# A change to a kernel

A Trainium2 kernel in raw Bass. Each change is traced through the code before it is run; then its result is given, and at the end why.

## The inputs

The reference program's inputs, by name, type and shape:

~~~text
x: float32 [8, 512, 512]
ctx_1024: float32 [8, 512, 512]
mask_1x1xSxS2_ik0: int32 [1, 1, 512, 512]
L0_xattn_wq: float32 [512, 512]
L0_xattn_wk: float32 [512, 64]
L0_xattn_wv: float32 [512, 64]
L0_xattn_wo: float32 [512, 512]
L0_ffn_Wr: float32 [512, 8]
L0_ffn_Wg: float32 [8, 512, 256]
L0_ffn_Wu: float32 [8, 512, 256]
L0_ffn_Wd: float32 [8, 256, 512]
L0_ffn_Sg: float32 [512, 512]
L0_ffn_Su: float32 [512, 512]
L0_ffn_Sd: float32 [512, 512]
L0_ffn_expert_bias: float32 [8]
~~~

## The kernel

This version passes the check below. Parts that the changes do not touch are left out, as marked.

~~~python
import math
from contextlib import ExitStack
import numpy as np
import concourse.bass as bass
from concourse import mybir
F32, F32R, I32, U32 = mybir.dt.float32, mybir.dt.float32r, mybir.dt.int32, mybir.dt.uint32
ALU = mybir.AluOpType
ACT = mybir.ActivationFunctionType
P = 128
B, L, D = 8, 512, 512
TOKENS = B * L
TILES = TOKENS // P
TT = L // P
DC = D // P
H, KVH, DK = 16, 2, 32
REP = H // KVH
KV = KVH * DK
GH = P // DK
HG = H // GH
Q_SLOTS = GH + 2
AHEAD = 6
DOUBLED = (1, 1, 0, 0)
OUT_STEPS = ((0, 4, 5),)
DVE_EVACUATES = ((1,), (0, 1), (0, 2), (1, 3), (2,), (), (1,), (3,), (1, 3), (), (0, 3), (0, 1, 3), (0, 1, 3), (), (0, 2), (3,))
PE_AT = {
    1: (('out', -1),), 6: (('kv', 0),), 8: (('q', 0), ('inverse', -1)), 10: (('spread', -1),), 11: (('q', 1),), 13: (('q', 2),), 14: (('q', 3),),
    16: (('qT', 2),), 17: (('out', 0),), 19: (('q', 4),), 20: (('q', 5), ('q', 6), ('q', 7)), 22: (('kv', 1),), 23: (('q', 8), ('q', 9)),
    24: (('inverse', 0),), 25: (('q', 10),), 26: (('q', 11), ('spread', 0)), 28: (('kT', 0),), 29: (('q', 12), ('q', 13)), 31: (('q', 14),),
    32: (('q', 15), ('qT', 3)), 33: (('out', 1),), 35: (('kT', 1),), 36: (('wo', 0),), 37: (('wo', 1),), 38: (('wo', 2),), 39: (('kv', 2),),
    40: (('inverse', 1),), 41: (('wo', 3),), 42: (('spread', 1),), 43: (('wo', 4),), 45: (('wo', 5), ('kv', 3)),
    47: (('wo', 6), ('wo', 7), ('qT', 4)), 49: (('kT', 2), ('out', 2)), 50: (('wo', 8),), 51: (('wo', 9), ('kT', 3)), 53: (('wo', 10),),
    55: (('wo', 11),), 56: (('inverse', 2),), 57: (('wo', 12),), 58: (('spread', 2),), 59: (('wo', 13),), 61: (('wo', 14),), 62: (('wo', 15),),
    63: (('qT', 5),),
}
ACT_AT = {
    6: (('xT', 0),), 16: (('inverse', -1),), 20: (('spread', -1),), 30: (('xT', 1), ('att_hi', -1)), 32: (('qT', 2),), 41: (('xT', 2),),
    48: (('inverse', 0),), 52: (('xT', 3), ('spread', 0)), 62: (('att_hi', 0),), 66: (('qT', 3),), 80: (('inverse', 1),), 84: (('spread', 1),),
    94: (('qT', 4), ('att_hi', 1)), 112: (('inverse', 2),), 116: (('spread', 2),), 126: (('qT', 5), ('att_hi', 2)),
}
DVE_AT = {
    1: (('stats', 0), ('moments', 0)), 6: (('kv', 0),), 8: (('stats', 1),), 9: (('moments', 1),), 13: (('att', -1),),
    15: (('inverse', 0), ('q', 0), ('stats', 2)), 17: (('q_low', 2), ('moments', 2)), 20: (('q', 1),), 23: (('stats', 3), ('kv', 1), ('moments', 3)),
    26: (('q', 2),), 28: (('kT', 0),), 29: (('att', 0),), 31: (('inverse', 1),), 32: (('q', 3), ('q_low', 3)), 36: (('kT', 1),), 39: (('kv', 2),),
    41: (('add', 0),), 45: (('att', 1),), 46: (('kv', 3),), 47: (('inverse', 2), ('add', 1)), 48: (('q_low', 4),), 49: (('kT', 2),), 51: (('kT', 3),),
    55: (('add', 2),), 61: (('att', 2),), 62: (('add', 3),), 63: (('inverse', 3), ('q_low', 5)),
# ... lines 46 to 57 left out
POOL_AT = {
    0: (('root', 0), ('x_low', 0)), 6: (('piece', 0),), 11: (('root', 1),), 12: (('piece', 1),), 15: (('x_low', 1), ('low', -1)),
    17: (('qsum', 0), ('k', 0)), 18: (('piece', 2),), 20: (('root', 2),), 21: (('x_low', 2),), 22: (('qsum', 1), ('piece', 3)),
    23: (('x_low', 3), ('qsum', 2)), 26: (('piece', 4),), 31: (('root', 3), ('low', 0)), 32: (('piece', 5),), 34: (('qsum', 3),), 38: (('k', 1),),
# ... lines 62 to 64 left out
ATTENTION_PLACES = {
    "xT_in": 135168, "ones": 212032, "x_in": 0, "ctx_in": 4096, "xT_hi": 8192, "xT_lo": 10240, "q_sin": 14336, "qT_hi": 16384, "qT_lo": 18432, "k_stack": 20480,
    "v": 22528, "wq_hi": 24576, "wq_lo": 32768, "q": 40960, "probs": 57344, "attT_hi": 73728, "inverseT": 88064, "spread": 90112, "att": 92160,
    "rope_q": 94208, "rope_k": 95232, "ident_r": 96256, "pick_raw": 96768, "pick": 97280, "probsT": 98304, "bias": 139264, "kT": 147456,
    "q_stack": 155648, "x_res": 167936, "wo_hi": 172032, "wo_lo": 180224, "attT_lo": 188416, "w_raw": 209984, "w_hi": 203776, "w_lo": 204800,
# ... lines 70 to 78 left out
BLOCK = TT * P
# ... lines 80 to 86 left out
MASKED = 2.0 ** 100
# ... lines 88 to 114 left out
def attention_phase(nc, ctx, psum, k, x_rows, xT_rows, ctx_rows, mask, wq, wk, wv, wo, x2_rows, wg, wu, wd, halves):
# ... lines 116 to 130 left out
    bias = sb("bias", [P, TT, L])
    wq_hi, wq_lo = sb("wq_hi", [P, DC, D], F32R), sb("wq_lo", [P, DC, D], F32R)
# ... lines 133 to 135 left out
    xT_in, ones = sb("xT_in", [P, 2, D]), sb("ones", [P, P])
    stats, moments, rstd = sb("stats", [P, 6]), sb("moments", [P, 2]), sb("rstd", [P, TT])
    xT_hi, xT_lo = sb("xT_hi", [P, D], F32R), sb("xT_lo", [P, D], F32R)
    q_sin = sb("q_sin", [P, D])
# ... lines 140 to 143 left out
    k_stack = sb("k_stack", [P, 2, KVH, 4, DK], F32R)
    kT = sb("kT", [P, 2, KVH, L], F32R)
# ... lines 146 to 153 left out
    probsT = sb("probsT", [P, TT * GH + sum(DOUBLED), L])
    att = sb("att", [P, L])
    attT_hi, attT_lo = sb("attT_hi", [P, 2 * HG - 1, L], F32R), sb("attT_lo", [P, 2 * HG - 1, L], F32R)
# ... lines 157 to 159 left out
    names = "const_in kv_in ident_in wo_in mask_in wq_rounded wo_rounded wo_split weights_split consts_ready half_ready bias_ready "
    names += "stats_ready aggregated moments_ready rstd_ready mean_filled wq_centred xT_rounded "
    names += "xT_split q_filled q_rotated kv_filled kv_read kT_filled kT_ready "
    names += "qT_filled qT_rounded qT_split inverse_filled inverseT_ready spread_filled spread_ready wo_filled x2_ready "
    names += "q_added k_added k_rounded k_split k_ready "
# ... lines 165 to 167 left out
    x_loaded, xT_loaded, ctx_loaded, res_loaded, stored = (
        [ctx.enter_context(nc.semaphore(f"a_{n}{i}")) for i in range(2)] for n in ("x_in", "xT_in", "ctx_in", "x_res", "stored"))
    wq_in, w_in = ([ctx.enter_context(nc.semaphore(f"a_{n}{i}")) for i in range(2)] for n in ("wq_in", "w_in"))
    stacked = [ctx.enter_context(nc.semaphore(f"a_stacked{i}")) for i in range(GH)]
    def there(part, kind, i):
        if kind in ("inverse", "spread", "out", "att", "att_hi", "low"):
            return part in ("middle", "last") or part == "first" and i >= 0 or part == "end" and i < 0 and kind != "out"
        if kind in ("qT", "q_low"):
            return part in ("first", "middle") or part == "last" and i < HG
        if kind in ("wo", "add", "residual", "store"):
            return part in ("middle", "last")
        if kind == "stack":
            return part in ("first", "middle") or part == "last" and i[0] < HG
        if kind in ("probs", "piece", "load", "save"):
            return part in ("first", "middle", "last")
        return part in ("first", "middle")
    def stages(part, table, at):
        return [(kind, i) for kind, i in table.get(at, ()) if there(part, kind, i)]
    def group_done(part, h):
        g = h // GH - 1
        return None if part == "first" and g < 0 else g
    start = []
    for t in range(TT):
# ... lines 191 to 198 stand in the diff
             "spread": (HG, 0, "spread_ready"), "wo": (TT, -1, "x2_ready")}
    def upto(b, kind, i):
        per, ahead, _ = KINDS[kind]
        return b * per + (ahead * per + i + 1)
    RINGED = ("kv", "kT", "qT", "inverse", "spread")
# ... lines 204 to 208 left out
    def ring_bank(part, kind, i):
        return RING[(start.index((kind, i)) + 2 if part == "start" else line.index((kind, i))) % len(RING)]
    def t_bank(h, t):
        return ring_bank("middle", "probs", TT * h + t)
    def product_bank(part, t):
        return (PRODUCT, OUT, 0, 1)[t] if part == "start" else (PRODUCT, TURN)[t % 2] if part == "end" else PRODUCT
    def in_bank_before(part, at):
        back = 0
        while True:
            at -= len(RING)
            if at < 0:
                at, back = at + len(line), back + 1
                if part == "first":
                    return [e for e in start if ring_bank("start", *e) == RING[at % len(RING)]][-1], back
# ... lines 223 to 235 left out
    def turned(h, t, tiles, c):
        at = [ring(h, i) for i in range(t, t + tiles)]
        step = at[1] - at[0] if tiles > 1 else 1
        if all(b - a == step for a, b in zip(at, at[1:])):
            return probsT[:, at[0]:at[-1] + 1:step, P * c:P * (c + 1)]
        apart = at[2] - at[0]
        pairs = probsT[:, at[0]:at[0] + 2 * apart].rearrange("p (a b) l -> p a b l", a=2)
# ... lines 243 to 248 stand in the diff
        if not isinstance(count, int) or count > 0:
            eng.wait_ge(signal, count)
    def bodies(eng, body):
        body("start", -1, 1)
        body("first", 0, 0)
        for i in range((B - 2) // 2):
            body("middle", 2 * i + 1, 1)
            body("middle", 2 * i + 2, 0)
        body("last", B - 1, 1)
        body("end", B, 0)
# ... lines 259 to 267 stand in the diff
            wait_count(sp, s["kv_filled"], b * TT + (TT + t - 1))
            sp.dma_start(ctx_in[:, t % 2], ctx_rows[b * TT + (TT + t)]).then_inc(ctx_loaded[t % 2], 16)
        def load_first(b):
            for t in range(2):
                load_x(b, t)
# ... lines 273 to 282 left out
        def stack(b, i, j):
            if j == 0:
                sp.wait_ge(s["qT_rounded"], upto(b, "qT", i))
                sp.wait_ge(s["qT_split"], upto(b, "qT", i))
# ... lines 287 to 301 left out
                sp.dma_start(half_rows[b, n // PARTS, n % PARTS, i], part[:].bitcast(F32)).then_inc(s["w_stored"], 16)
        def body(part, b, par, more=True):
            if part == "start":
                for dst, src in ((ident, k["ident"]), (pick_raw, k["pick"])):
                    sp.dma_start(dst[:], src).then_inc(s["ident_in"], 16)
                for c in range(DC):
# ... lines 308 to 317 stand in the diff
                sp.wait_ge(s["qT_rounded"], 1)
                copy_queries(0, 0)
                copy_queries(0, 1)
                sp.wait_ge(s["qT_split"], 1)
                copy_queries(0, 2)
# ... lines 323 to 336 left out
            for u in range(H * TT):
                if part == "last" and u in (29, 41, 42, 58):
                    next(following)
                for kind, i in stages(part, SP_AT, u):
                    if kind == "x" and (more or i < TT):
                        load_x(b, i)
# ... lines 343 to 364 left out
    def on_gpsimd(pool, following):
        def inverse_root(b, t):
            pool.wait_ge(s["moments_ready"], upto(b, "xT", t))
            alone(pool, s["passed"])
            wait_count(pool, s["q_rotated"], upto(b, "q", t) - TT)
            nc.gpsimd.tensor_tensor(rstd[:, t:t + 1], moments[:, 1:2], half[:], ALU.pow).then_inc(s["rstd_ready"], 1)
        def x_low(b, t):
            pool.wait_ge(s["xT_rounded"], upto(b, "xT", t))
            nc.gpsimd.tensor_tensor(xT_lo[:], xT_in[:, t % 2], xT_hi[:].bitcast(F32), ALU.subtract).then_inc(s["xT_split"], 1)
        def finish_k(b, t):
            n = upto(b, "kv", t)
            pool.wait_ge(s["kv_read"], n)
            nc.gpsimd.tensor_tensor(k_rot[:], k_cos[:], k_sin[:], ALU.add).then_inc(s["k_added"], 1)
            kr = k_rot[:].rearrange("p (h d) -> p h d", h=KVH)
            pool.wait_ge(s["k_added"], n)
            alone(pool, s["passed"])
            wait_count(pool, s["kT_ready"], n - 2)
# ... lines 382 to 384 left out
            nc.gpsimd.tensor_tensor(k_stack[:, t % 2, :, 1], kr, k_stack[:, t % 2, :, 0].bitcast(F32), ALU.subtract).then_inc(s["k_split"], 1)
# ... lines 386 to 388 left out
        def finish_q(b, par, t):
            pool.wait_ge(s["q_rotated"], upto(b, "q", t))
            nc.gpsimd.tensor_tensor(q[:, 1 - par, t], q[:, 1 - par, t], q_sin[:], ALU.add).then_inc(s["q_added"], 1)
        def output_low(b, par, g):
            at = att_slot(par, g)
            pool.wait_ge(s["att_rounded"], upto(b, "spread", g))
            nc.gpsimd.tensor_tensor(attT_lo[:, at], att[:], attT_hi[:, at].bitcast(F32), ALU.subtract).then_inc(s["att_split"], 1)
        def split_wo(par):
# ... lines 397 to 400 left out
            nc.gpsimd.tensor_tensor(wo_lo[:], q[:, 1 - par], wo_hi[:].bitcast(F32), ALU.subtract).then_inc(s["wo_split"], 1)
        def split_piece(b, n):
# ... lines 403 to 406 left out
            nc.gpsimd.tensor_copy(w_hi[:], w_raw[:, n % 2]).then_inc(s["w_rounded"], 1)
            pool.wait_ge(s["w_rounded"], b * PIECES + (n + 1))
            nc.gpsimd.tensor_tensor(w_lo[:], w_raw[:, n % 2], w_hi[:].bitcast(F32), ALU.subtract).then_inc(s["w_ready"], 1)
        def body(part, b, par):
            if part == "start":
                nc.gpsimd.memset(ones[:], 1.0 / D).then_inc(s["half_ready"], 1)
                nc.gpsimd.memset(half[:], -0.5).then_inc(s["half_ready"], 1)
# ... lines 414 to 427 stand in the diff
                output_low(b - 1, 1 - par, HG - 2)
                output_low(b, par, -1)
                split_piece(b - 1, PIECES - 1)
                return
            if part == "first":
                split_wo(par)
            for u in range(H * TT):
                if part == "last" and u in (38, 50, 51):
                    next(following)
                for kind, i in stages(part, POOL_AT, u):
                    if part == "last" and (kind, i) in (("low", HG - 2), ("piece", PIECES - 1)):
                        continue
                    if kind == "root":
                        inverse_root(b, i)
                    elif kind == "x_low":
                        x_low(b, i)
                    elif kind == "k":
                        finish_k(b, i)
                    elif kind == "qsum":
                        finish_q(b, par, i)
                    elif kind == "low":
                        output_low(b, par, i)
                    elif kind == "piece":
                        split_piece(b, i)
        bodies(pool, body)
# ... lines 453 to 466 stand in the diff
        def copy_spread(part, b, g):
            act.wait_ge(s["spread_filled"], upto(b, "spread", g))
            wait_count(act, s["att_ready"], upto(b, "spread", g - 1))
            nc.scalar.activation(spread[:], psum[:, ring_bank(part, "spread", g)], ACT.Copy).then_inc(s["spread_ready"], 1)
        def exp(b, h, t):
            act.wait_ge(s["low_ready"], b * (H * TT) + (TT * h + t + 1))
            if h % GH == 0 and t == 0:
                wait_count(act, s["inverse_ready"], b * HG + (h // GH - 1))
            nc.scalar.activation(probs[:, h % 2, t], probs[:, h % 2, t], ACT.Exp, bias=low[:, h % H, t:t + 1], scale=-1.0,
                                 accum_out=total[:, h // GH % 2, t, h % GH:h % GH + 1]).then_inc(s["probs_ready"], 1)
        def evacuate(b, h, t):
            if evacuated_by_act(h, t):
                act.wait_ge(s["t_filled"], b * (H * TT) + (TT * h + t + 1))
                nc.scalar.activation(probsT[:, ring(h, t)], psum[:, t_bank(h, t)], ACT.Copy).then_inc(s["t_freed_act"], 1)
# ... lines 481 to 483 left out
        def output_high(b, par, g):
            at = att_slot(par, g)
            act.wait_ge(s["att_ready"], upto(b, "spread", g))
            nc.scalar.activation(attT_hi[:, at], att[:], ACT.Copy).then_inc(s["att_rounded"], 1)
        def beside(part, b, par, at):
            for kind, i in stages(part, ACT_AT, at):
                if kind == "xT":
                    turned_x(part, b, i)
                if kind == "qT":
# ... lines 493 to 497 left out
                if kind == "att_hi":
                    output_high(b, par, i)
        def body(part, b, par):
            if part == "start":
                act.dma_start(wkv[:, :, 0:KV], wk.rearrange("(c p) n -> p c n", p=P)).then_inc(s["kv_in"], 16)
# ... lines 503 to 516 stand in the diff
                    act.dma_start(q_stack[DK * r:DK * (r + 1), j].bitcast(F32), part_of[DK * j:DK * (j + 1)].bitcast(F32)).then_inc(stacked[j], 16)
                for t in range(TT):
                    exp(b, H, t)
                exp(b, H + 1, 0)
                exp(b, H + 1, 1)
                turned_q(part, b, HG + 1)
# ... lines 523 to 537 left out
    def on_tensor(pe, following):
# ... lines 539 to 548 left out
        def in_ring(part, b, kind, i):
# ... lines 550 to 556 left out
            return psum[:, ring_bank(part, kind, i)]
# ... lines 558 to 573 left out
        def turn_k(part, b, t):
            pe.wait_ge(s["k_ready"], upto(b, "kT", t))
            out = in_ring(part, b, "kT", t)
            for i in range(KVH):
                last = nc.tensor.transpose(out[:, P * i:P * (i + 1)].bitcast(F32R), k_stack[:, t % 2, i].rearrange("p r d -> p (r d)"), ident_r[:])
            last.then_inc(s["kT_filled"], 1)
        def turn_q(part, b, par, i):
            batch, g = (par, i) if i < HG else (1 - par, i - HG)
            if g == 0:
                pe.wait_ge(s["q_added"], upto(b, "q", TT - 1))
            four(in_ring(part, b, "qT", i), lambda t: q[:, batch, t, P * g:P * (g + 1)], ident).then_inc(s["qT_filled"], 1)
# ... lines 585 to 593 left out
        def product(out, left_hi, left_lo, right_hi, right_lo, c):
            nc.tensor.matmul(out, left_hi, right_hi[:, c], start=(c == 0), stop=False)
            nc.tensor.matmul(out, left_hi, right_lo[:, c], start=False, stop=False)
            return nc.tensor.matmul(out, left_lo, right_hi[:, c], start=False, stop=(c == DC - 1))
        def project_q(part, b, t, c):
            if c == 0:
                pe.wait_ge(s["xT_rounded"], upto(b, "xT", t))
                pe.wait_ge(s["xT_split"], upto(b, "xT", t))
                if t > 0 and part != "start":
                    pe.wait_ge(s["q_rotated"], upto(b, "q", t - 1))
                elif part == "first":
# ... lines 605 to 611 stand in the diff
            bank = product_bank(part, t)
            if c == 0:
                if t == 0:
                    pe.wait_ge(s["wo_split"], 1)
                    pe.wait_ge(s["att_split"], upto(b, "spread", -1))
                    if part == "middle":
                        pe.wait_ge(s["q_rotated"], upto(b, "q", TT - 1))
# ... lines 619 to 625 left out
            last = product(psum[:, bank], attT_hi[:, at, P * t:P * (t + 1)], attT_lo[:, at, P * t:P * (t + 1)], wo_hi, wo_lo, c)
            if c == DC - 1:
                last.then_inc(s["wo_filled"], 1)
        def scores(b, par, h, t):
            batch, at = (par, h) if h < H else (1 - par, h - H)
            if t == 0:
                pe.wait_ge(stacked[h % GH], b * (64 * HG) + 64 * (h // GH + 1))
                if at == 0:
                    pe.wait_ge(s["kT_ready"], upto(b, "kT", TT - 1))
            wait_count(pe, s["low_ready"], b * (H * TT) + (TT * h + t - 1))
            nc.tensor.matmul(psum[:, t % 2], q_stack[:, stack_slot(h), P * t:P * (t + 1)], kT[:, batch, at // REP], start=True, stop=True).then_inc(s["s_filled"], 1)
# ... lines 637 to 640 left out
        def weighted(b, par, g, t, tiles, between=None):
# ... lines 642 to 646 left out
            batch, at = (par, g) if g >= 0 else (1 - par, g + HG)
# ... lines 648 to 656 left out
        def beside(part, b, par, u):
            for kind, i in stages(part, PE_AT, u):
                if kind == "kv":
                    project_kv(part, b, i)
                if kind == "kT":
                    turn_k(part, b, i)
                if kind == "qT":
                    turn_q(part, b, par, i)
# ... lines 665 to 676 left out
        def body(part, b, par):
            if part == "start":
                mean_of_weights()
                pe.wait_ge(s["kv_in"], 32)
                for t in range(TT):
                    project_kv(part, b, t)
                    for c in range(DC):
# ... lines 684 to 691 stand in the diff
                scores(b, par, H + 1, 0)
                scores(b, par, H + 1, 1)
                turn_q(part, b, par, HG + 1)
                return
            if part == "end":
                turn_inverse(part, b, -1)
                for t, tiles, after in OUT_STEPS:
                    if TT * (GH * HG - 1) + after >= H * TT:
# ... lines 700 to 711 left out
            if part == "first":
                pe.wait_ge(s["q_rotated"], upto(b, "q", TT - 1))
# ... lines 714 to 716 left out
    def on_vector(dve, following):
        def stats_of(b, t):
            n = upto(b, "xT", t)
            dve.wait_ge(x_loaded[t % 2], b * 32 + (48 + 16 * (t // 2)))
            nc.vector.bn_stats(stats[:], x_in[:, t % 2]).then_inc(s["stats_ready"], 1)
        def moments_of(b, t):
            n = upto(b, "xT", t)
            dve.wait_ge(s["stats_ready"], n)
            alone(dve, s["passed"])
            wait_count(dve, s["rstd_ready"], n - 1)
            alone(dve, s["passed"])
# ... lines 728 to 733 stand in the diff
        def times(out, src, table, scale):
            if scale is None:
                return nc.vector.tensor_tensor(out, src, table, ALU.mult)
            return nc.vector.scalar_tensor_tensor(out, src, scale, table, ALU.mult, ALU.mult)
        def rotate(src, table, t, heads, cos_part, sin_part, scale=None):
# ... lines 739 to 745 left out
        def projected_kv(part, b, par, t):
# ... lines 747 to 749 left out
            kv = psum[:, ring_bank(part, "kv", t)]
            rotate(kv[:, 0:KV], rope_k, t, KVH, k_cos[:], k_sin[:])
            nc.vector.tensor_copy(v[:, 1 - par, t], kv[:, KV:2 * KV]).then_inc(s["kv_read"], 1)
        def projected_q(part, b, par, t):
            n = upto(b, "q", t)
            dve.wait_ge(s["q_filled"], n)
            wait_count(dve, s["q_added"], n - 1)
            if part == "first" and t == 0:
                dve.wait_ge(s["wo_split"], 1)
            dve.wait_ge(s["rstd_ready"], upto(b, "xT", t))
            rotate(psum[:, product_bank(part, t)], rope_q, t, H, q[:, 1 - par, t], q_sin[:], rstd[:, t:t + 1]).then_inc(s["q_rotated"], 1)
        def turned_k(part, b, par, t):
            dve.wait_ge(s["kT_filled"], upto(b, "kT", t))
            nc.vector.tensor_copy(kT[:, 1 - par, :, P * t:P * (t + 1)],
                                  psum[:, ring_bank(part, "kT", t), 0:KVH * P].rearrange("p (h t) -> p h t", h=KVH)).then_inc(s["kT_ready"], 1)
        def lowest(b, h, t):
            dve.wait_ge(s["s_filled"], b * (H * TT) + (TT * h + t + 1))
            alone(dve, s["passed"])
            nc.vector.tensor_tensor_reduce(probs[:, h % 2, t], psum[:, t % 2], bias[:, t], 1.0, HUGE, ALU.add, ALU.min,
                                           low[:, h % H, t:t + 1]).then_inc(s["low_ready"], 1)
        def evacuate(b, h, t):
            if not evacuated_by_act(h, t):
                dve.wait_ge(s["t_filled"], b * (H * TT) + (TT * h + t + 1))
                nc.vector.tensor_copy(probsT[:, ring(h, t)], psum[:, t_bank(h, t)]).then_inc(s["t_freed_vec"], 1)
        def invert(b, g):
            n = b * (2 * HG) + 2 * (g + 1)
# ... lines 776 to 780 left out
            nc.vector.tensor_tensor(inverse_hl[:, :, 1], inverse[:], inverse_hl[:, :, 0].bitcast(F32), ALU.subtract).then_inc(s["inverse_ready"], 1)
        def scale(b, g):
# ... lines 783 to 786 left out
            nc.vector.tensor_tensor(att[:], psum[:, OUT], spread[:], ALU.mult).then_inc(s["att_ready"], 1)
        def add_residual(part, b, t):
            bank = product_bank(part, t)
            dve.wait_ge(s["wo_filled"], upto(b, "wo", t))
            dve.wait_ge(res_loaded[t % 2], b * 32 + (16 * (t // 2) - 16))
            nc.vector.tensor_tensor(x_res[:, t % 2], psum[:, bank], x_res[:, t % 2], ALU.add).then_inc(s["x2_ready"], 1)
        def beside(part, b, par, u):
            for kind, i in stages(part, DVE_AT, u):
                if kind == "stats":
                    stats_of(b, i)
                if kind == "moments":
                    moments_of(b, i)
                if kind == "q_low":
                    q_low(part, b, i)
                if kind == "kv":
                    projected_kv(part, b, par, i)
                if kind == "kT":
                    turned_k(part, b, par, i)
# ... lines 805 to 810 left out
                if kind == "add":
                    add_residual(part, b, i)
        def body(part, b, par):
            if part == "start":
                dve.wait_ge(s["ident_in"], 32)
                nc.vector.tensor_copy(ident_r[:], ident[:]).then_inc(s["consts_ready"], 1)
                nc.vector.tensor_copy(pick[:], pick_raw[:]).then_inc(s["consts_ready"], 1)
                nc.vector.tensor_scalar(inverseT[:].rearrange("p (t n) -> p t n", t=TT), ident[:].unsqueeze(1).broadcast_to([P, TT, P]), 0.0, None, ALU.mult).then_inc(s["consts_ready"], 1)
                dve.wait_ge(s["mean_filled"], 1)
                for c in range(DC):
                    nc.vector.tensor_tensor(probs[:, 0, c], probs[:, 0, c], psum[:, 1], ALU.subtract).then_inc(s["wq_centred"], 1)
# ... lines 822 to 845 stand in the diff
                lowest(b, H + 1, 1)
                q_low(part, b, HG + 1)
                return
            if part == "end":
                next(following)
# ... lines 851 to 863 left out
def ffn_phase(nc, ctx, psum, attention, k, x2_rows, xn_rows, out_rows, xn_all, out_all, wr, sg, su, sd, expert_bias, pairs, halves, tile_table):
# ... lines 865 to 878 left out
    (sg_hi, sg_lo), (su_hi, su_lo), (sd_hi, sd_lo) = (
        [put(f"{n}_{part}", [P, DC, D], F32R, at=base + SLOT + MATRIX * (2 * i + q)) for q, part in enumerate(("hi", "lo"))]
# ... lines 881 to 883 left out
    hT_hi, hT_lo = (put(f"hT_{part}", [P, FS // P, BLOCK], F32R, at=slot3 + 16 * BLOCK + MATRIX * q) for q, part in enumerate(("hi", "lo")))
    turned = where[0]
    xT = put("xT", [P, DC, BLOCK])
# ... lines 887 to 893 left out
    unused = put("unused", [P, SLOTS // P, 2], I32)
    table_row = put("table_row", [1, COLUMNS * P], I32)
    pairs_sb = put("pairs_sb", [P, VISITS, 2], I32)
# ... lines 897 to 905 left out
    token, slot, pair = put("token", [P, TT]), put("slot", [P, 2, TT, 2], I32), put("pair", [P, 2, TT, 2, 2], I32)
    counts_i, n_tiles, ends = put("counts_i", [P, 2, E], I32), put("n_tiles", [P, 2, E]), put("ends", [P, 2, 2, E])
    before, table_f, table = put("before", [P, 2, E]), put("table_f", [P, COLUMNS]), put("table", [P, COLUMNS], I32)
# ... lines 909 to 913 left out
    names += "moments_ready rstd_ready xn_ready xT_filled xT_copied xT_rounded xT_split gate_filled squashed gated up_filled hid_ready h_rounded h_split down_filled acc_ready "
# ... lines 915 to 928 left out
    def on_sync(sp):
        def load_x(j, t):
            sp.dma_start(x_in[:, TT * (j % 2) + t], x2_rows[TT * j + t]).then_inc(x_loaded[TT * (j % 2) + t], 16)
        def reload_x(j, t):
            if j < BLOCKS:
                sp.wait_ge(acc_stored[t], 16 * (j - 1))
                load_x(j, t)
# ... lines 936 to 945 left out
        sp.wait_ge(attention["q_filled"], TILES)
        sp.wait_ge(attention["kv_filled"], TILES)
        sp.wait_ge(attention["q_added"], TILES)
# ... lines 949 to 956 left out
        for j in range(2):
            for t in range(TT):
                load_x(j, t)
# ... lines 960 to 1017 left out
    def on_gpsimd(pool):
        def inverse_root(n):
            pool.wait_ge(s["moments_ready"], n + 1)
            nc.gpsimd.tensor_tensor(rstd[:, n % 2:n % 2 + 1], moments[:, n % 2, 1:2], half[:], ALU.pow).then_inc(s["rstd_ready"], 1)
# ... lines 1022 to 1034 left out
        def round_weights(hi, i):
            pool.wait_ge(s[f"raw_in{i}"], 16)
            alone(pool, s["passed"])
            for c in range(DC):
                last = nc.gpsimd.tensor_copy(hi[:, c], raw[:, i, c])
            last.then_inc(s["rounded"], 1)
        def split_weights(lo, hi, i):
            pool.wait_ge(s["rounded"], i + 1)
            for c in range(DC):
                last = nc.gpsimd.tensor_tensor(lo[:, c], raw[:, i, c], hi[:, c].bitcast(F32), ALU.subtract)
# ... lines 1045 to 1047 left out
        pool.wait_ge(attention["q_filled"], TILES)
# ... lines 1049 to 1051 left out
        pool.wait_ge(attention["qT_filled"], HG * (B - 1))
        round_weights(su_hi, 1)
        yield
        pool.wait_ge(attention["qT_filled"], HG * B)
        split_weights(su_lo, su_hi, 1)
        yield
        inverse_root(0)
        inverse_root(1)
        inverse_root(2)
        yield
        inverse_root(3)
# ... lines 1063 to 1066 left out
        for c in range(DC):
            last = nc.gpsimd.tensor_tensor(sd_lo[:, c], raw[:, 2, c], sd_hi[:, c].bitcast(F32), ALU.subtract)
        last.then_inc(s["sd_split"], 1)
        inverse_root(TT)
        for i in range(2):
            pool.wait_ge(attention["stored"][i], 16 + 16 * TILES // 2)
        for j in range(BLOCKS - 1):
            if j > 0:
                for t in range(TT):
                    inverse_root(TT * (j + 1) + t)
# ... lines 1077 to 1079 left out
            else:
                for t in range(1, TT):
                    inverse_root(TT + t)
# ... lines 1083 to 1100 left out
        def give(n):
# ... lines 1102 to 1113 left out
            pool.indirect_dma_start(out=out_all, out_offset=bass.IndirectOffsetOnAxis(ap=pairs_sb[:, n, 0:1], axis=0), in_=y[:, n % Y_SLOTS], in_offset=None,
                                    bounds_check=TOKENS - 1, oob_is_err=False, compute_op=ALU.add).then_inc(added[n % 2], 16)
# ... lines 1116 to 1123 left out
    def on_scalar(act):
        def load_raw(src, i):
            act.dma_start(raw[:, i], src.rearrange("(c p) n -> p c n", p=P)).then_inc(s[f"raw_in{i}"], 16)
        def round_weights(hi, i):
            act.wait_ge(s[f"raw_in{i}"], 16)
            nc.scalar.activation(hi[:], raw[:, i], ACT.Copy).then_inc(s["rounded"], 1)
        def x_copy(n):
            j, t = n // TT, n % TT
            act.wait_ge(s["xT_filled"], n + 1)
            if t == 0 and j > 0:
                act.wait_ge(s["part_filled"], j)
                act.wait_ge(s["xT_split"], TT * j)
            nc.scalar.activation(xT[:, :, P * t:P * (t + 1)], psum[:, XT + n % 2].rearrange("p (c k) -> p c k", c=DC), ACT.Copy).then_inc(s["xT_copied"], 1)
        def x_high(n):
# ... lines 1138 to 1141 left out
            nc.scalar.activation(xT_half[:, j % 2, 0, :, P * t:P * (t + 1)], xT[:, :, P * t:P * (t + 1)], ACT.Copy).then_inc(s["xT_rounded"], 1)
# ... lines 1143 to 1148 left out
        def h_high(j, f):
# ... lines 1150 to 1153 left out
            nc.scalar.activation(hT_hi[:, f], hidden[:, n % 2], ACT.Copy).then_inc(s["h_rounded"], 1)
        def copy_part(j):
# ... lines 1156 to 1158 left out
            nc.scalar.activation(part_sb[:], psum[:, VOTES], ACT.Copy).then_inc(s["part_copied"], 1)
# ... lines 1160 to 1163 left out
        act.wait_ge(attention["out_filled"], HG * B)
        for j in range(GH):
            act.wait_ge(attention["stacked"][j], 64 * HG * B)
# ... lines 1167 to 1188 left out
        def v_x_high(n):
# ... lines 1190 to 1192 left out
            nc.scalar.activation(vT_hi[:, n % 2], psum[:, XT + n % 2], ACT.Copy).then_inc(s["v_xT_rounded"], 1)
# ... lines 1194 to 1198 left out
        def v_hidden_high(n):
# ... lines 1200 to 1202 left out
            nc.scalar.activation(vhT_hi[:, n % 2], psum[:, HT + n % 2, 0:F], ACT.Copy).then_inc(s["v_hT_rounded"], 1)
        def weigh(n):
# ... lines 1205 to 1207 left out
            nc.scalar.activation(y[:, n % Y_SLOTS], psum[:, DOWN + n % 2], ACT.Copy, scale=pairs_sb[:, n, 1:2].bitcast(F32)).then_inc(s["v_y_ready"], 1)
# ... lines 1209 to 1218 left out
    def on_tensor(pe):
# ... lines 1220 to 1230 left out
        def across(j, f, out, hi, lo):
            for c in range(DC):
                mm = three(out, hi[:, c, P * f:P * (f + 1)], lo[:, c, P * f:P * (f + 1)], xT_half[:, j % 2, 0, c], xT_half[:, j % 2, 1, c], c == 0, c == DC - 1)
            return mm
        def gate(j, f):
            if f == 0:
                pe.wait_ge(s["xT_rounded"], TT * (j + 1))
                pe.wait_ge(s["xT_split"], TT * (j + 1))
# ... lines 1239 to 1255 left out
        def votes(j):
# ... lines 1257 to 1259 left out
            for c in range(DC):
                mm = nc.tensor.matmul(psum[32 * c:32 * (c + 1), VOTES], router[:, c], xT[:, c], start=True, stop=True)
# ... lines 1262 to 1374 left out
    def on_vector(dve):
# ... lines 1376 to 1380 left out
        def moments_of(n):
            dve.wait_ge(x_loaded[n % (2 * TT)], 16 * (n // (2 * TT) + 1))
            then(nc.vector.bn_stats(stats[:], x_in[:, n % (2 * TT)]))
            then(nc.vector.bn_aggr(moments[:, n % 2], stats[:]))
            nc.vector.tensor_scalar(moments[:, n % 2, 1:2], moments[:, n % 2, 1:2], EPS, None, ALU.add).then_inc(s["moments_ready"], 1)
        def normalise(n):
# ... lines 1387 to 1390 left out
            nc.vector.tensor_scalar(xn[:, n % XN_SLOTS], x_in[:, n % (2 * TT)], moments[:, n % 2, 0:1], rstd[:, n % 2:n % 2 + 1],
                                    ALU.subtract, ALU.mult).then_inc(s["xn_ready"], 1)
        def x_low(n):
            j, t = n // TT, n % TT
            dve.wait_ge(s["xT_rounded"], n + 1)
            nc.vector.tensor_tensor(xT_half[:, j % 2, 1, :, P * t:P * (t + 1)], xT[:, :, P * t:P * (t + 1)],
                                    xT_half[:, j % 2, 0, :, P * t:P * (t + 1)].bitcast(F32), ALU.subtract).then_inc(s["xT_split"], 1)
        def gated(j, f):
            n = TT * j + f
            dve.wait_ge(s["squashed"], n + 1)
            nc.vector.scalar_tensor_tensor(act_half[:, n % 2], act_half[:, n % 2], 1.0, psum[:, GATE], ALU.add, ALU.mult).then_inc(s["gated"], 1)
        def make_hidden(j, f):
# ... lines 1403 to 1407 left out
            nc.vector.scalar_tensor_tensor(hidden[:, n % 2], act_half[:, n % 2], 0.5, psum[:, UP], ALU.mult, ALU.mult).then_inc(s["hid_ready"], 1)
        def h_low(j, f):
            n = TT * j + f
            dve.wait_ge(s["h_rounded"], n + 1)
            nc.vector.tensor_tensor(hT_lo[:, f], hidden[:, n % 2], hT_hi[:, f].bitcast(F32), ALU.subtract).then_inc(s["h_split"], 1)
        def add(j, t):
# ... lines 1414 to 1416 left out
            nc.vector.tensor_tensor(x, psum[:, DOWN + n % 2], x, ALU.add).then_inc(s["acc_ready"], 1)
        def by_expert(ap):
            return ap.rearrange("p (t e) -> p t e", t=TT)
        def choose(j):
            dve.wait_ge(s["logits_filled"], j + 1)
            then(nc.vector.tensor_tensor(logits[:], by_expert(psum[:, SMALL, LOGITS]), router_bias[:].unsqueeze(1).broadcast_to([P, TT, E]), ALU.add))
# ... lines 1423 to 1425 left out
            nc.vector.tensor_tensor(gap[:], best[:, :, 1], best[:, :, 0], ALU.subtract).then_inc(s["gap_ready"], 1)
# ... lines 1427 to 1431 left out
            nc.vector.tensor_tensor(chosen[:, 0], numbers, best_f[:, :, 0:1].broadcast_to([P, TT, E]), ALU.is_equal)
            then(nc.vector.tensor_tensor(chosen[:, 1], numbers, best_f[:, :, 1:2].broadcast_to([P, TT, E]), ALU.is_equal))
            nc.vector.tensor_copy(prefix[:, 0], prefix[:, TT])
            then(nc.vector.tensor_tensor(picked[:], chosen[:, 0], chosen[:, 1], ALU.add))
            for t in range(TT - 1):
                then(nc.vector.tensor_tensor(prefix[:, t + 1], prefix[:, t], picked[:, t], ALU.add))
            nc.vector.tensor_tensor(prefix[:, TT], prefix[:, TT - 1], picked[:, TT - 1], ALU.add).then_inc(s["picked_ready"], 1)
        def assign(j):
            dve.wait_ge(s["e_gap_ready"], j + 1)
            then(nc.vector.tensor_scalar(gate_sum[:], e_gap[:], 1.0, None, ALU.add))
            then(nc.vector.reciprocal(gates[:, :, 0], gate_sum[:]))
            then(nc.vector.tensor_tensor(gates[:, :, 1], gates[:, :, 0], e_gap[:], ALU.mult))
            dve.wait_ge(s["rank_filled"], j + 1)
            nc.vector.tensor_tensor(junk[:, 0], by_expert(psum[:, SMALL, RANK]), chosen[:, 0], ALU.mult)
            then(nc.vector.tensor_tensor(junk[:, 1], by_expert(psum[:, SMALL, RANK]), chosen[:, 1], ALU.mult))
            then(nc.vector.tensor_reduce(place[:], junk[:], mybir.AxisListType.X, ALU.add))
            then(nc.vector.scalar_tensor_tensor(slot_f[:], best_f[:], float(TOKENS), place[:].rearrange("p k t -> p t k"), ALU.mult, ALU.add))
# ... lines 1449 to 1453 left out
            nc.vector.tensor_scalar(token[:], token[:], float(BLOCK), None, ALU.add).then_inc(s["pair_ready"], 1)
        def tiles_of_experts():
            then(nc.vector.tensor_scalar(before[:, 0], psum[:, SMALL, COUNTS], float(P - 1), None, ALU.add))
# ... lines 1457 to 1462 left out
            for src, shift in enumerate((1, 2, 4)):
                src %= 2
                then(nc.vector.tensor_copy(ends[:, 1 - src, :, 0:shift], ends[:, src, :, 0:shift]))
                then(nc.vector.tensor_tensor(ends[:, 1 - src, :, shift:E], ends[:, src, :, shift:E], ends[:, src, :, 0:E - shift], ALU.add))
        def visits_of_experts():
            then(nc.vector.tensor_scalar(before[:, 0], ends[:, 1, 0], columns[:, 0:1], None, ALU.is_le))
            then(nc.vector.tensor_tensor_reduce(before[:, 1, 0:E - 1], before[:, 0, 0:E - 1], n_tiles[:, 0, 0:E - 1], 1.0, 0.0, ALU.mult, ALU.add, table_f[:, 4:5]))
            then(nc.vector.tensor_tensor_reduce(before[:, 1, 0:E - 1], before[:, 0, 0:E - 1], n_tiles[:, 1, 0:E - 1], 1.0, 0.0, ALU.mult, ALU.add, table_f[:, 2:3]))
            then(nc.vector.tensor_reduce(table_f[:, 0:1], before[:, 0, 0:E - 1], mybir.AxisListType.X, ALU.add))
            then(nc.vector.tensor_tensor(table_f[:, 1:2], columns[:, 0:1], table_f[:, 4:5], ALU.subtract))
            then(nc.vector.tensor_scalar(table_f[:, 1:2], table_f[:, 1:2], float(P), None, ALU.mult))
            then(nc.vector.scalar_tensor_tensor(table_f[:, 1:2], table_f[:, 0:1], float(TOKENS), table_f[:, 1:2], ALU.mult, ALU.add))
            then(nc.vector.tensor_scalar(table_f[:, 0:1], table_f[:, 2:3], 1.0, None, ALU.add))
            then(nc.vector.scalar_tensor_tensor(table_f[:, 4:5], columns[:, 0:1], -1.0, table_f[:, 4:5], ALU.add, ALU.max))
        def ring_of_experts():
            then(nc.vector.tensor_scalar(before[:, 0], ends[:, 1, 1], columns[:, 0:1], None, ALU.is_le))
            then(nc.vector.tensor_scalar(n_tiles[:, 0, E - 1:E], ends[:, 1, 0, E - 2:E - 1], -1.0, float(VISITS), ALU.mult, ALU.add))
            then(nc.vector.tensor_reduce(table_f[:, 5:6], before[:, 0], mybir.AxisListType.X, ALU.add))
            then(nc.vector.tensor_scalar(table_f[:, 5:6], table_f[:, 5:6], float(E - 1), None, ALU.min))
            then(nc.vector.tensor_scalar(before[:, 0], ends[:, 1, 1], columns[:, 0:1], 1.0, ALU.subtract, ALU.is_le))
# ... lines 1483 to 1486 left out
        def v_x_low(n):
# ... lines 1488 to 1490 left out
            nc.vector.tensor_tensor(vT_lo[:, n % 2], psum[:, XT + n % 2], vT_hi[:, n % 2].bitcast(F32), ALU.subtract).then_inc(s["v_xT_split"], 1)
        def v_gate(n):
            dve.wait_ge(s["v_squashed"], n + 1)
            nc.vector.scalar_tensor_tensor(v_hidden[:, n % 2], v_hidden[:, n % 2], 1.0, psum[:, GATE_UP + n % 2, 0:F], ALU.add, ALU.mult).then_inc(s["v_gated"], 1)
            dve.wait_ge(s["v_gated"], n + 1)
            nc.vector.scalar_tensor_tensor(v_hidden[:, n % 2], v_hidden[:, n % 2], 0.5, psum[:, GATE_UP + n % 2, F:2 * F], ALU.mult, ALU.mult).then_inc(s["v_hidden_ready"], 1)
        def v_hidden_low(n):
# ... lines 1498 to 1500 left out
            nc.vector.tensor_tensor(vhT_lo[:, n % 2], psum[:, HT + n % 2, 0:F], vhT_hi[:, n % 2].bitcast(F32), ALU.subtract).then_inc(s["v_hT_split"], 1)
# ... lines 1502 to 1579 left out
        psum = ctx.enter_context(nc.psum_tensor("psum", [P, 8, 512], F32))
# ... lines 1581 to 1625 left out
~~~

## The check

Each version is built for the chip and then run in the instruction-level simulator with its race detector on. The run must end, and the outputs must be finite and agree with the reference within bounds. A version can fail by a data race, a semaphore race, a deadlock, NaN or inf, wrong values, a read of memory that it has not written, or a refusal by the build. The simulator fills memory that was never written with NaN and refuses most reads of bytes that still belong to an earlier tile. The race detector takes semaphore waits and drains, with what follows from them, as order. Queue order serves between TensorE's matmuls and transposes, except in the row-tile case below; on another engine it does not order a compute instruction's write after an earlier compute instruction's read, whatever the distance. It also counts as data races, when nothing orders them, two engines on one PSUM bank and 32-partition quadrant, reads included; two matmuls from different row tiles of one tiling mode into one bank and quadrant; and two Pool instructions in which different Q7 cores both read or both write the same 16 partitions, the cores being counted from each operand's start partition. A wait on an engine's compute instruction covers its earlier compute instructions. Most reads of SBUF or PSUM bytes last written under another tensor's name are refused, padding included.

## Change 1, to the kernel above

~~~diff
--- before.py
+++ after.py
@@ -191,8 +191,7 @@
         start += [("kv", t)]
         if t > 0:
             start += [("kT", t - 1)]
-    start += [("kT", TT - 1)]
-    start += [("qT", HG), ("qT", HG + 1)]
+    start += [("qT", HG), ("kT", TT - 1), ("qT", HG + 1)]
     before = {"middle": "middle", "last": "middle", "end": "last"}
     KINDS = {"xT": (TT, 1, "xT_split"), "q": (TT, 1, "q_rotated"), "kv": (TT, 1, "kv_read"),
              "kT": (TT, 1, "kT_ready"), "qT": (HG, 0, "qT_split"), "inverse": (HG, 0, "inverseT_ready"),
@@ -243,6 +242,8 @@
         return pairs[:, :, 0:2, P * c:P * (c + 1)]
     def stack_slot(h):
         return h % GH + (GH if h % GH < Q_SLOTS - GH and h // GH % 2 else 0)
+    def turned_x_in(part, t):
+        return (attT_hi[:, 0], attT_lo[:, 0]) if part == "start" and t % 2 else (xT_hi[:], xT_lo[:])
     def att_slot(par, g):
         return (HG * par + g) if 0 <= g < HG - 1 else HG - 1
     def wait_count(eng, signal, count):
@@ -259,9 +260,13 @@
     def on_sync(sp, following):
         for i in range(2):
             sp.sem_inc(stored[i], 16)
-        def load_x(b, t):
+        def load_xT(b, t):
             wait_count(sp, s["xT_split"], b * TT + (TT + t - 1))
             sp.dma_start(xT_in[:, t % 2], xT_rows[b * TT + (TT + t)]).then_inc(xT_loaded[t % 2], 16)
+        def load_x(b, t):
+            load_xT(b, t)
+            load_x_rows(b, t)
+        def load_x_rows(b, t):
             wait_count(sp, s["stats_ready"], b * TT + (TT + t - 1))
             sp.dma_start(x_in[:, t % 2], x_rows[b * TT + (TT + t)]).then_inc(x_loaded[t % 2], 16)
         def load_ctx(b, t):
@@ -308,10 +313,14 @@
                     sp.dma_start(probs[:, 0, c], wq[P * c:P * (c + 1)]).then_inc(wq_in[c // 2], 16)
                 for t in range(2):
                     load_ctx(b, t)
-                    load_x(b, t)
+                    load_xT(b, t)
+                for t in range(2):
+                    load_x_rows(b, t)
                 for t in range(2, TT):
-                    load_x(b, t)
                     load_ctx(b, t)
+                    load_xT(b, t)
+                    load_x_rows(b, t)
+                sp.dma_start(probsT[:, 0:TT].bitcast(I32), mask.rearrange("a b (t p) k -> p (a b t) k", p=P)).then_inc(s["mask_in"], 16)
                 sp.dma_start(q[:, par], wo.rearrange("(c p) n -> p c n", p=P)).then_inc(s["wo_in"], 16)
                 load_piece(0, 0)
                 load_piece(0, 1)
@@ -414,14 +423,11 @@
                 pool.wait_ge(s["half_ready"], 2)
                 x_low(b, 0)
                 inverse_root(b, 0)
-                inverse_root(b, 1)
                 for t in range(TT):
                     finish_k(b, t)
                     if t + 1 < TT:
-                        x_low(b, t + 1)
-                    finish_q(b, par, t)
-                    if t + 2 < TT:
-                        inverse_root(b, t + 2)
+                        inverse_root(b, t + 1)
+                        finish_q(b, par, t)
                 return
             if part == "end":
                 next(following)
@@ -453,14 +459,18 @@
     def on_scalar(act, following):
         def turned_x(part, b, t):
             act.wait_ge(xT_loaded[t % 2], b * 32 + (48 + 16 * (t // 2)))
-            wait_count(act, s["q_filled"], upto(b, "q", t - 1))
-            nc.scalar.activation(xT_hi[:], xT_in[:, t % 2], ACT.Copy).then_inc(s["xT_rounded"], 1)
+            wait_count(act, s["q_filled"], upto(b, "q", t - (2 if part == "start" else 1)))
+            nc.scalar.activation(turned_x_in(part, t)[0], xT_in[:, t % 2], ACT.Copy).then_inc(s["xT_rounded"], 1)
         def turned_q(part, b, i):
             act.wait_ge(s["qT_filled"], upto(b, "qT", i))
             for j in range(GH):
                 wait_count(act, stacked[j], b * (64 * HG) + 64 * i)
             alone(act, s["passed"])
             nc.scalar.activation(qT_hi[:], psum[:, ring_bank(part, "qT", i)], ACT.Copy).then_inc(s["qT_rounded"], 1)
+        def turned_k(part, b, par, t):
+            act.wait_ge(s["kT_filled"], upto(b, "kT", t))
+            nc.scalar.activation(kT[:, 1 - par, :, P * t:P * (t + 1)],
+                                 psum[:, ring_bank(part, "kT", t), 0:KVH * P].rearrange("p (h t) -> p h t", h=KVH), ACT.Copy).then_inc(s["kT_ready"], 1)
         def turned_inverse(part, b, g):
             act.wait_ge(s["inverse_filled"], upto(b, "inverse", g))
             nc.scalar.activation(inverseT[0:2 * GH], psum[0:2 * GH, ring_bank(part, "inverse", g)], ACT.Copy).then_inc(s["inverseT_ready"], 1)
@@ -503,14 +513,17 @@
                 act.dma_start(wkv[:, :, KV:2 * KV], wv.rearrange("(c p) n -> p c n", p=P)).then_inc(s["kv_in"], 16)
                 for dst, src in ((rope_k, k["rope_k"]), (rope_q, k["rope_q"])):
                     act.dma_start(dst[:], src).then_inc(s["const_in"], 16)
-                act.dma_start(probsT[:, 0:TT].bitcast(I32), mask.rearrange("a b (t p) k -> p (a b t) k", p=P)).then_inc(s["mask_in"], 16)
                 turned_x(part, b, 0)
                 for c in range(DC):
                     act.wait_ge(s["wq_centred"], c + 1)
                     nc.scalar.activation(wq_hi[:, c], probs[:, 0, c], ACT.Copy).then_inc(s["wq_rounded"], 1)
                 for t in range(1, TT):
                     turned_x(part, b, t)
+                    if t >= 2:
+                        turned_k(part, b, par, t - 2)
+                turned_k(part, b, par, TT - 2)
                 turned_q(part, b, HG)
+                turned_k(part, b, par, TT - 1)
                 act.wait_ge(s["qT_split"], 1)
                 for j, r in ((0, 3), (1, 0), (1, 1), (1, 2), (1, 3)):
                     part_of = qT_hi if r < 2 else qT_lo
@@ -605,7 +618,8 @@
                     pe.wait_ge(s["q_rotated"], upto(b, "q", -1))
             if t == 0 and part == "start":
                 pe.wait_ge(s["weights_split"], c + 1)
-            last = product(psum[:, product_bank(part, t)], xT_hi[:, P * c:P * (c + 1)], xT_lo[:, P * c:P * (c + 1)], wq_hi, wq_lo, c)
+            hi, lo = turned_x_in(part, t)
+            last = product(psum[:, product_bank(part, t)], hi[:, P * c:P * (c + 1)], lo[:, P * c:P * (c + 1)], wq_hi, wq_lo, c)
             if c == DC - 1:
                 last.then_inc(s["q_filled"], 1)
         def project_out(part, b, par, t, c):
@@ -684,8 +698,8 @@
                         project_q(part, b, t, c)
                     if t > 0:
                         turn_k(part, b, t - 1)
+                turn_q(part, b, par, HG)
                 turn_k(part, b, TT - 1)
-                turn_q(part, b, par, HG)
                 pe.wait_ge(s["q_rotated"], upto(b, "q", TT - 1))
                 for t in range(TT):
                     scores(b, par, H, t)
@@ -728,6 +742,10 @@
             nc.vector.bn_aggr(moments[:], stats[:]).then_inc(s["aggregated"], 1)
             dve.wait_ge(s["aggregated"], n)
             nc.vector.tensor_scalar(moments[:, 1:2], moments[:, 1:2], EPS, None, ALU.add).then_inc(s["moments_ready"], 1)
+        def x_low(part, b, t):
+            hi, lo = turned_x_in(part, t)
+            dve.wait_ge(s["xT_rounded"], upto(b, "xT", t))
+            nc.vector.tensor_tensor(lo, xT_in[:, t % 2], hi.bitcast(F32), ALU.subtract).then_inc(s["xT_split"], 1)
         def q_low(part, b, i):
             dve.wait_ge(s["qT_rounded"], upto(b, "qT", i))
             nc.vector.tensor_tensor(qT_lo[:], psum[:, ring_bank(part, "qT", i)], qT_hi[:].bitcast(F32), ALU.subtract).then_inc(s["qT_split"], 1)
@@ -822,24 +840,24 @@
                 for c in range(DC):
                     dve.wait_ge(s["wq_rounded"], c + 1)
                     nc.vector.tensor_tensor(wq_lo[:, c], probs[:, 0, c], wq_hi[:, c].bitcast(F32), ALU.subtract).then_inc(s["weights_split"], 1)
-                for t in range(2):
-                    stats_of(b, t)
-                    moments_of(b, t)
+                x_low(part, b, 1)
+                stats_of(b, 0)
+                moments_of(b, 0)
                 dve.wait_ge(s["const_in"], 32)
                 for t in range(TT):
                     projected_kv(part, b, par, t)
-                    if t == 0:
-                        dve.wait_ge(s["mask_in"], 16)
-                        nc.vector.tensor_scalar(bias[:], probsT[:, 0:TT].bitcast(I32), 0.0, MASKED, ALU.is_equal, ALU.mult).then_inc(s["bias_ready"], 1)
+                    if t + 1 < TT:
+                        stats_of(b, t + 1)
+                        moments_of(b, t + 1)
                     projected_q(part, b, par, t)
-                    if t > 0:
-                        turned_k(part, b, par, t - 1)
                     if t + 2 < TT:
-                        stats_of(b, t + 2)
-                        moments_of(b, t + 2)
-                turned_k(part, b, par, TT - 1)
+                        x_low(part, b, t + 2)
+                dve.wait_ge(s["q_rotated"], upto(b, "q", TT - 1))
+                nc.vector.tensor_tensor(q[:, 1 - par, TT - 1], q[:, 1 - par, TT - 1], q_sin[:], ALU.add).then_inc(s["q_added"], 1)
+                q_low(part, b, HG)
+                dve.wait_ge(s["mask_in"], 16)
+                nc.vector.tensor_scalar(bias[:], probsT[:, 0:TT].bitcast(I32), 0.0, MASKED, ALU.is_equal, ALU.mult).then_inc(s["bias_ready"], 1)
                 dve.wait_ge(s["bias_ready"], 1)
-                q_low(part, b, HG)
                 for t in range(TT):
                     lowest(b, H, t)
                 lowest(b, H + 1, 0)
~~~

### Trace

1. Hunks in order.
- `start`: `("qT", HG)` moves ahead of `("kT", TT - 1)`, which changes ring banks.
- `turned_x_in`: new selector, giving attT slot 0 for odd t in "start".
- Sync: `load_x` is split into `load_xT` and `load_x_rows`, and the mask load moves here (`mask_in`, probsT).
- Pool start: only `x_low(b, 0)` stays, roots are interleaved, and the last `finish_q` is dropped.
- ACT: the `q_filled` lag is 2 in "start", `turned_k` is new (kT, `kT_ready`), and the mask DMA leaves.
- PE: operands come from `turned_x_in`, and `turn_q(HG)` precedes `turn_k(TT - 1)`.
- DVE: new `x_low` (`xT_split`), an own add for q tile 3 (`q_added`), `turned_k` removed, and bias made late.

2. Ring order. `start` is now kv0, kv1, kT0, kv2, kT1, kv3, kT2, qT4, kT3, qT5. PE issues project_kv(t), project_q(t), turn_k(t-1), then turn_q(HG), turn_k(3), the scores and turn_q(HG+1). The list and the issue order match. The body of `in_ring` is left out. `KINDS` names `kT_ready` and `qT_split` as the release signals, and both are still incremented.

3. New buffers. `attT_hi` starts at 73728 and holds 7 x 2048 = 14336 bytes, ending at 88064 where `inverseT` starts. `attT_lo` runs from 188416 to 202752, below `w_hi` at 203776. Slot 0 is [128, 512] F32R, the shape of `xT_hi`. ACT writes hi, DVE writes lo, and PE reads both under the same names. For t=3, ACT waits on `upto(-1, "q", 1)` = 2, so project_q(1) has finished with slot 0. For t=2 it waits on 1, so project_q(0) has finished with `xT_hi`. For t=1 the count is 0 and there is no wait; slot 0 has no earlier user among the printed lines.

4. Loads. `load_xT(-1, 2)` waits for `xT_split` at -4 + (4+2-1) = 1, and t=3 waits for 2. The rows wait for `stats_ready` 1 and 2. `load_ctx` waits for `kv_filled` 1 and 2. The mask DMA follows on the SP queue and bias waits for `mask_in` 16. Nothing before the scores needs bias, so no cycle forms there.

5. Pool against DVE for deadlock.
- DVE: `projected_kv(0)`, stats and moments of 1 (needs `rstd_ready` 1), `projected_q(0)`, `x_low(2)`.
- Pool: `x_low(0)`, root 0, `finish_k(0)` (`kv_read` 1), root 1 (`moments_ready` 2), `finish_q(0)` (`q_rotated` 1).
- `projected_q(1)` waits for `q_added` 1, which `finish_q(0)` gives without needing it.
- Last trip: `finish_k(3)` waits for `kT_ready` 2. ACT reaches turned_k(1) after turned_x(3), which needs `q_filled` 2. That closes.

6. Is `q_added` now met by different increments? Pool gives 1 to 3 and DVE gives the fourth. `projected_q(3)` waits for `wait_count(dve, s["q_added"], n - 1)` = 3 before DVE's own add, so all three Pool increments precede it. The add also waits for `q_rotated` 4. This one is ordered.

7. Is `kT_ready` ordered across the switch of engine? ACT gives 1 to 4 in "start". `scores(b, par, H, 0)` on PE waits for `upto(-1, "kT", 3)` = 4, and DVE's next kT copy needs a later `kT_filled` from PE. ACT's four therefore precede DVE's fifth.

8. Is `xT_split` ordered the same way? The increments in "start" are Pool's `x_low(b, 0)` and DVE's `x_low(part, b, 1)`, then 2 and 3 on DVE. DVE's tile 2 sits after `projected_q(0)`, which waits for `q_filled` 1; PE had to see `xT_split` 1 before that. What puts tile 1 after Pool's tile 0? DVE before it waits for `ident_in`, `mean_filled`, `wq_rounded` c+1, then `xT_rounded` = `upto(-1, "xT", 1)` = 2. ACT's turned_x(1) waits for `xT_loaded[1]` 16 and a `q_filled` count of 0, which `wait_count` skips. ACT's work in between waits only for `wq_centred`, from DVE.

9. Could Pool enter that chain through hidden code? `mean_of_weights` is left out and may well wait for `half_ready`, whose increments come from the memsets ahead of `x_low(b, 0)`. That orders the memsets, not the subtract that follows them. Pool's subtract waits for `half_ready` 2 and `xT_rounded` 1, and only `xT_split` 1 announces it. No printed wait on DVE or ACT before tile 1 consumes that signal or any later Pool one (`rstd_ready` is first waited for after tile 1). The two increments are unordered.

10. Who waits on the value 1? `project_q(part, b, 0, 0)` has `pe.wait_ge(s["xT_split"], upto(b, "xT", t))` = 1, then reads `xT_lo`. `load_xT(-1, 2)` waits for 1, then overwrites `xT_in[:, 0]`. If DVE's tile 1 increment lands first, PE reads `xT_lo` before Pool has written it, and SP overwrites bytes Pool is still reading. In the replaced code all four increments came from Pool in program order, so value 1 meant tile 0. Now either increment can supply it. The Trainium skill's architecture page says engines run in parallel and synchronize only through semaphores, so Pool's likely head start during the weight splitting is timing and not order.

11. Remaining places.
- DVE `x_low(3)` writes `attT_lo[:, 0]` after `xT_rounded` 4, hence after `q_filled` 2.
- `q_low(HG)` waits for `qT_rounded` 1; ACT's turned_q(HG) stands before its turned_k(3), and PE's turn_q needs `q_added` 4, given before `q_low`. No cycle.
- ACT reads PSUM kT banks after `kT_filled`, a legal PSUM read with an SBUF F32R output.
- Scores reuse banks 0 and 1 after `q_rotated` 4.

12. Weighing. Space, shapes, operands and the wait graph close. The one open fault is `xT_split`, which two engines with no order between them increment while waits for 1 and 2 depend on which increment arrived. In the likely timing Pool lands first and the values are right, so a detector report is expected before any wrong number. The same looseness could surface as a data race on `xT_lo` or `xT_in`, but the ambiguous wait is the root. The forecast is a semaphore race at `xT_split`.

Verdict before the run: it fails with a semaphore race (chance of passing: 15 in 100).

### Result

The version failed with a semaphore race.

~~~text
SemaphoreRace: DVE (I-27806) increments semaphore 119:a_xT_split from 1 to 2 and is not ordered after PE (I-10758)'s wait for it >= 1, which can be met by Pool (I-3236) (incremented it to 1) and also by this update: on hardware the wait may pass after either.
~~~

## Trying a fix

Steps 8 to 10 found it: Pool's `x_low(b, 0)` raises `a_xT_split` to 1, DVE's `x_low(part, b, 1)` to 2, and PE's wait for 1 in `project_q` can take either. DVE's first increment needs an order after Pool's.

~~~diff
--- before.py
+++ after.py
@@ -841,4 +841,5 @@
                     dve.wait_ge(s["wq_rounded"], c + 1)
                     nc.vector.tensor_tensor(wq_lo[:, c], probs[:, 0, c], wq_hi[:, c].bitcast(F32), ALU.subtract).then_inc(s["weights_split"], 1)
+                dve.wait_ge(s["xT_split"], 1)
                 x_low(part, b, 1)
                 stats_of(b, 0)
~~~

At the new wait only Pool can have supplied the 1, so DVE's increments follow the one that PE and `load_xT` count. Pool's subtract needs only its memsets and `xT_rounded` 1, neither of which depends on DVE's tile 1, so no cycle forms. `q_added` and `kT_ready` change engines with order. The remaining risk is a hidden fault in the reordered ring or the left-out bodies of `in_ring` and `alone`; a pass is likelier. Chance of passing: 82 in 100.

The patched version passed the check.

The run confirms that one wait closes the reported race and that no second fault shows in the simulator; the patched version was not run on a chip. The patch cures the fault: Pool's subtract now precedes DVE's first `xT_split` increment. It holds tile 1's subtract, and DVE's work behind it, until Pool's subtract of tile 0 is done. The split across two engines stays. The order after Pool's increment was not the only one that would serve: an order after both waits for 1, in `project_q` and in `load_xT`, would also do.

## Why change 1 failed

The message applies this rule: an increment that may stand in for the one a wait was meant to count is a race, unless it is ordered after that wait or after the increments it counts. Before the change, Pool's program order gave that order. ACT's wait for `q_filled` 1 in `turned_x(1)` also put the second increment after PE's wait for 1; the new lag of 2 in "start" drops that wait.

A chip could give wrong values (not run): an operand read too early, or an input overwritten under a read.

The trace in hindsight. Steps 8 to 10 decided it, and they hold. One clause of step 12 is false: it counts the wait for 2 as ambiguous. DVE's tile 2 stands after `moments_of(b, 1)`, which waits for `rstd_ready` 1, and Pool gives that from root 0, after its subtract. So 2 always means tiles 0 and 1, and only the wait for 1 is loose. Step 9 guesses at the left-out `mean_of_weights`; the result confirms that nothing there orders Pool's subtract before DVE's update. The data race on `xT_lo` or `xT_in` in steps 10 and 12 is a possible consequence of the same looseness, and the patched version does not have it. Step 2 leaves the body of `in_ring` unseen; the patched version's pass agrees with its reading.

To carry over. When some of the increments of one counting semaphore move to another engine, check for each wait that every increment it does not count is ordered after that wait or after the increments it counts, and not merely by likely timing.
